# A change to a kernel

A Trainium2 kernel in raw Bass. Each change is traced through the code before it is run; then its result is given, and at the end why.

## The inputs

From the reference program:

~~~python
kernel_name = 'mk_adaln_d2_jaxref_r8_0e26ff'
~~~

The reference program's inputs, by name, type and shape:

~~~text
L0_attn_x: float32 [4, 1024, 128]
L0_attn_W_in: float32 [128, 512]
L0_attn_b_in: float32 [512]
L0_attn_conv_w: float32 [256, 1, 4]
L0_attn_conv_b: float32 [256]
L0_attn_A: float32 [256, 16]
L0_attn_C: float32 [256, 16]
L0_attn_Dp: float32 [256]
L0_attn_W_out: float32 [256, 128]
L0_attn_b_out: float32 [128]
L0_ffn_w_ln1: float32 [128]
L0_ffn_Wq: float32 [128, 1024]
L0_ffn_Wkva: float32 [128, 48]
L0_ffn_Wkvb: float32 [16, 512]
L0_ffn_Wo: float32 [1024, 128]
L0_ffn_w_ln2: float32 [128]
L0_ffn_Wgate: float32 [128, 8]
L0_ffn_expert_bias: float32 [8]
L0_ffn_Wg: float32 [8, 128, 64]
L0_ffn_Wu: float32 [8, 128, 64]
L0_ffn_Wd: float32 [8, 64, 128]
L0_ffn_sWg: float32 [1, 128, 64]
L0_ffn_sWu: float32 [1, 128, 64]
L0_ffn_sWd: float32 [1, 64, 128]
L0_c: float32 [4, 128]
L0_wmod: float32 [128, 768]
L1_attn_Wd_q_w: float32 [128, 64]
L1_attn_Wd_q_b: float32 [64]
L1_attn_Wu_q_w: float32 [64, 128]
L1_attn_Wu_q_b: float32 [128]
L1_attn_Wq_r_w: float32 [64, 128]
L1_attn_Wq_r_b: float32 [128]
L1_attn_Wk_r_w: float32 [128, 128]
L1_attn_Wk_r_b: float32 [128]
L1_attn_Wd_kv_w: float32 [128, 64]
L1_attn_Wd_kv_b: float32 [64]
L1_attn_Wu_k_w: float32 [64, 128]
L1_attn_Wu_k_b: float32 [128]
L1_attn_Wu_v_w: float32 [64, 128]
L1_attn_Wu_v_b: float32 [128]
L1_attn_Wo_w: float32 [128, 128]
L1_attn_Wo_b: float32 [128]
L1_ffn_Wr: float32 [128, 8]
L1_ffn_W1: float32 [8, 128, 512]
L1_ffn_b1: float32 [8, 512]
L1_ffn_W2: float32 [8, 512, 128]
L1_ffn_b2: float32 [8, 128]
L1_ffn_fw1: float32 [128, 512]
L1_ffn_fb1: float32 [512]
L1_ffn_fw2: float32 [512, 128]
L1_ffn_fb2: float32 [128]
L1_c: float32 [4, 128]
L1_wmod: float32 [128, 768]
~~~

## The kernel

This version passes the check below. Parts that the changes do not touch are left out, as marked.

~~~python
import numpy as np
from contextlib import ExitStack, contextmanager
import concourse.bass as bass
from concourse import mybir
F32 = mybir.dt.float32
BF16 = mybir.dt.bfloat16
ALU = mybir.AluOpType
ACT = mybir.ActivationFunctionType
AX = mybir.AxisListType
B, T, D = 4, 1024, 128
N = B * T
E = 256
# ... lines 13 to 15 left out
NG = H // HG
CH = 512
LN_EPS = 1e-5
NEG = -1e30
# ... lines 20 to 33 left out
        ctx.sems = []
# ... lines 35 to 40 left out
def semaphore(nc, ctx, name):
    ctx.sems.append(nc.alloc_semaphore(name))
    return ctx.sems[-1]
def begin(nc, S, A):
    with stage(nc) as ctx:
        def sb(name, shape):
            return ctx.enter_context(nc.sbuf_tensor("b_" + name, shape, F32))
# ... lines 48 to 51 left out
        xc, sq, rows = sb("xc", [D, N]), sb("sq", [D, N]), sb("rows", [D, 128])
        ps = ctx.enter_context(nc.psum_tensor("b_ps", [D, N], F32))
# ... lines 54 to 166 left out
def layernorm(nc, S, l, kind, issue=None, absorb=False):
    shift, scale = 3 * kind, 3 * kind + 1
# ... lines 169 to 171 left out
        rows = ctx.enter_context(nc.sbuf_tensor(f"rows{l}{kind}", [D, 128], F32))
        ps = ctx.enter_context(nc.psum_tensor(f"ps_ln{l}{kind}", [D, N], F32))
# ... lines 174 to 231 left out
def rmsnorm(nc, S, src, dst, weight, name, issue=None):
    with stage(nc) as ctx:
        sq = ctx.enter_context(nc.sbuf_tensor(f"sq_{name}", [D, N], F32))
        rows = ctx.enter_context(nc.sbuf_tensor(f"rows_{name}", [D, 128], F32))
        ps = ctx.enter_context(nc.psum_tensor(f"ps_{name}", [D, N], F32))
        squared, squared_dve, meansq, root, inverted, spread = [semaphore(nc, ctx, f"{name}_{x}") for x in
# ... lines 238 to 270 left out
def recurrent(nc, S, A):
    PAD = 3
    with ExitStack() as outer:
        xconv = outer.enter_context(nc.sbuf_tensor("xconv", [128, 2, N], F32))
        sz = outer.enter_context(nc.sbuf_tensor("sz", [128, 2, N], F32))
# ... lines 276 to 280 left out
        with stage(nc) as ctx:
            ROUNDS, TOLERANCE, STEPS = 6, 1e-5, 64
            xp = ctx.enter_context(nc.sbuf_tensor("xp", [128, 2, B, PAD + T], F32))
# ... lines 284 to 470 left out
                def add(c):
                    for k, b in enumerate(ORDER):
                        dve.wait_ge(out_ready, B * c + k + 1)
                        dve.scalar_tensor_tensor(out=S.xT[:, batch(b, c)], in0=ps_o[b][:, :], scalar=S.mod[:, 0, 2, b:b + 1],
                                                 in1=S.xT[:, batch(b, c)], op0=ALU.mult, op1=ALU.add).then_inc(added, 1)
# ... lines 476 to 481 left out
def latent_weights(nc, ctx, S, A):
    def sb(name, shape):
        return ctx.enter_context(nc.sbuf_tensor("l_" + name, shape, F32))
# ... lines 485 to 489 left out
    W.loaded = semaphore(nc, ctx, "l_weights_loaded")
    W.count = 12
def load_latent_weights(sp, S, A):
    W = S.latent
    for to, x in ((W.WqnT, "Wq_nT"), (W.Wo, "Wo0")):
# ... lines 495 to 497 left out
    for to, x in ((W.Wk, "WkA"), (W.Wl, "Wkv_l"), (W.cos, "cosP"), (W.sin, "sinP"), (W.one_row, "one_row"), (W.mask, "mask_wide"),
                  (W.sums, "sums_of0")):
# ... lines 500 to 505 left out
def latent_scores(nc, S, A, xn):
    R, M, KT, NGR = 16, 17, T // 128, B * NG
    NQ, NOB, NB, PR, NFIRST = 3, 4, 3, 4, 6
    STEPS = [(c, kt, max(c * CH, kt * 128), (c + 1) * CH - max(c * CH, kt * 128)) for c in range(2) for kt in range(4 * c + 4)]
    NI = len(STEPS)
    FIRST = sum(s[0] == 0 for s in STEPS)
    DIAGONAL = [i for i, (c, kt, q0, _) in enumerate(STEPS) if q0 == kt * 128]
    ND = len(DIAGONAL)
    NORM_AT = FIRST
# ... lines 515 to 563 left out
    for n, first, last, lo, hi in edges:
        span = [n * NI + k for k in range(first, last + 1)]
        weight = [STEPS[k % NI][3] + 256 for k in span]
        total, at, share = sum(cost(u) for u in units[lo:hi]), lo, 0
# ... lines 568 to 583 left out
    with stage(nc) as ctx:
        def sb(name, shape, dt=F32):
            return ctx.enter_context(nc.sbuf_tensor("l_" + name, shape, dt))
        def sem(name):
            return semaphore(nc, ctx, "l_" + name)
        W = S.latent
        Wq, Wk, Wl, Wvo, cos, sin, one_row, mask = W.Wq, W.Wk, W.Wl, W.Wvo, W.cos, W.sin, W.one_row, W.mask
        Q = [sb(f"Q{i}", [128, 2, 2, CH]) for i in range(NQ)]
        Qh = [sb(f"Qh{i}", [128, 2, T], BF16) for i in range(2)]
        Ql = [sb(f"Ql{i}", [128, 2, T], BF16) for i in range(2)]
        K = [sb(f"K{i}", [128, T]) for i in range(2)]
        Kh = [sb(f"Kh{i}", [128, T], BF16) for i in range(2)]
        Kl = [sb(f"Kl{i}", [128, T], BF16) for i in range(2)]
        V = [sb(f"V{i}", [128, KT, M]) for i in range(B)]
# ... lines 598 to 605 left out
        m_half, m_neg = sb("m_half", [128, 2, 2, 2, KT]), [sb(f"m_neg{c}", [128, 2, 2, KT // 2]) for c in range(2)]
# ... lines 607 to 610 left out
        rows = sb("rows", [128, 128])
        squared_act, squared_dve, meansq, root, row_inverted, spread, scaled = [
            sem(x) for x in ("squared_act", "squared_dve", "meansq", "root", "row_inverted", "spread", "scaled")]
        cleared, ones_set = sem("cleared"), sem("ones_set")
# ... lines 615 to 617 left out
        st_ready, consumed, selected, pv_done = sem("st_ready"), sem("consumed"), sem("selected"), sem("pv_done")
# ... lines 619 to 627 left out
        def place(u):
# ... lines 629 to 634 left out
        def _(sp):
# ... lines 636 to 648 left out
            def spread_sums(n):
# ... lines 650 to 659 left out
                at = 64 * (n % 2)
# ... lines 661 to 672 left out
        def _(pe):
            def tile(k):
                return ps_t[:, k % NB, :]
            def emit(u):
# ... lines 677 to 681 left out
                if kind == "max":
                    _, n, qt, p, lo, w = unit
# ... lines 684 to 734 left out
            def values(n, i):
                c, kt, q0, w = STEPS[i]
                pe.wait_ge(consumed, slot["s", n, i, 1] + 1)
                if i in DIAGONAL:
                    pe.wait_ge(selected, 2 * (n * ND + DIAGONAL.index(i) + 1))
                if kt == 0 and (n or i):
                    pe.wait_ge(o_kept, 2 * n + c)
                if i == 0 and n % NG == 0:
                    pe.wait_ge(tile_freed, v_tile[n // NG] + 1)
                final = i + 1 == NI or STEPS[i + 1][0] != c
                for j in range(HG):
                    last = pe.matmul(ps_o[32 * j:32 * j + M, q0 - c * CH:CH], V[n // NG][:, kt, :],
                                     P[(2 * (n * NI + i) + j // 2) % PR][:, j % 2, 0:w], start=(kt == 0), stop=final)
                last.then_inc(pv_done, 1)
# ... lines 749 to 765 left out
            def square_sums(b):
# ... lines 767 to 770 left out
                for k in range(4):
                    for c in range(2):
                        h, q, at = 4 * (b // 2) + k, 2 * (b % 2) + c, c * CH + k * 128
# ... lines 774 to 880 left out
        def _(pool):
# ... lines 882 to 909 left out
            for n in range(NGR):
                for i, (c, kt, q0, w) in enumerate(STEPS):
                    if i in DIAGONAL:
                        for p in range(2):
                            e = 2 * (n * NI + i) + p
                            pool.wait_ge(consumed, slot["s", n, i, p] + 1)
                            pool.affine_select(P[e % PR][:, :, 0:128], P[e % PR][:, :, 0:128], [[0, 2], [1, 128]], ALU.is_ge, 0.0,
                                               base=0, channel_multiplier=-1).then_inc(selected, 1)
# ... lines 918 to 926 left out
        def _(dve):
            def scale(b):
# ... lines 929 to 941 left out
            def take(u):
# ... lines 943 to 945 left out
                if kind == "max":
                    _, n, qt, p, lo, w = unit
                    for a in range(2):
                        ps = ps_t[:, (t + a) % NB, 0:w]
                        to = m_half[:, lo // CH, a, p, qt:qt + 1]
# ... lines 951 to 974 left out
            def settle(h):
                tiles = slice(h % 2 * KT // 2, (h % 2 + 1) * KT // 2)
                dve.wait_ge(tile_freed, reduced_by[h])
                if h >= 2:
                    dve.wait_ge(m_turned, h - 1)
                dve.tensor_tensor(m_neg[h % 2][:, :, :, :], m_half[:, 0, :, :, tiles], m_half[:, 1, :, :, tiles], ALU.min).then_inc(m_ready, 1)
            def invert(n):
                dve.wait_ge(flat_loaded, 16 * (n + 1))
                dve.reciprocal(flat[n % 2][:, :], flat[n % 2][:, :]).then_inc(inverted, 1)
# ... lines 984 to 1018 left out
def head_weights(nc, ctx, S, A):
    def sb(name, shape):
        return ctx.enter_context(nc.sbuf_tensor("h_" + name, shape, F32))
# ... lines 1022 to 1025 left out
    W.loaded = semaphore(nc, ctx, "h_weights_loaded")
    W.count = 14
def load_head_weights(sp, S, A):
    W = S.head
    for to, x in ((W.Wd[:, 0, :], "Wd_q"), (W.Wd[:, 1, :], "Wd_kv"), (W.bd[0:64, :], "bd_q"), (W.bd[64:128, :], "bd_kv"),
                  (W.Wu[:, 0, :], "Wq_r1"), (W.Wu[:, 1, :], "Wu_q"), (W.Wk[:, :], "Wk_r1"), (W.Wkv[64:128, 0, :], "Wu_k"), (W.Wkv[64:128, 1, :], "Wu_v"), (W.bv[:, :], "bvG"),
                  (W.cos[:, :], "cos1"), (W.sin[:, :], "sin1"), (W.sums[:, :], "sums_of")):
        sp.dma_start(to, A[x]).then_inc(W.loaded, 16)
    sp.dma_start(W.Wo[:, :, :], A["WoG1"].rearrange("p (g d) -> p g d", g=2)).then_inc(W.loaded, 16)
def head_attention(nc, S, A):
    M, KT, NGR, MP = 9, T // 128, B * NG, 3
    QP, KP = (0, 0, 0, 1, 1, 2), (0, 1, 2, 0, 1, 0)
    D6 = 8 * len(QP)
# ... lines 1039 to 1055 stand in the diff
    for n in range(NGR):
        for i in range(NI):
            if i in TURNS and 2 * n + 1 + TURNS.index(i) < 2 * NGR:
                order.append(("turn", 2 * n + 1 + TURNS.index(i)))
# ... lines 1060 to 1062 left out
    item = {x: k for k, x in enumerate(order)}
    sums1 = nc.dram_tensor("sums1", [NGR, 128, T], F32).ap()
    inv1 = nc.dram_tensor("inverse_sums1", [NGR, HG, T], F32).ap()
    with stage(nc) as ctx:
        def sb(name, shape, dt=F32):
            return ctx.enter_context(nc.sbuf_tensor("h_" + name, shape, dt))
        def sem(name):
            return semaphore(nc, ctx, "h_" + name)
        W = S.head
        Wd, bd, Wk, Wo, bv = W.Wd, W.bd, W.Wk, W.Wo, W.bv
        G = S.heads
        ct, a_, Q, K, V, loads = G.ct, G.a, G.Q, G.K, G.V, G.loads
        bo = sb("bo", [D, B])
        P = [sb(f"P{i}", [128, 2, CH]) for i in range(PR)]
        o = [sb(f"o{i}", [128, T]) for i in range(NOB)]
        packed = [sb(f"packed{i}", [128, T]) for i in range(2)]
        inv = [sb(f"inv{i}", [128, T]) for i in range(2)]
# ... lines 1080 to 1085 stand in the diff
        m_parts = [sb(f"m_parts{c}", [128, HG, MP, KT // 2], BF16) for c in range(2)]
        m_row = [sb(f"m_row{c}", [HG * MP * KT // 2, 128], BF16) for c in range(2)]
        ps_st = [ctx.enter_context(nc.psum_tensor(f"h_ps_st{i}", [128, 2, CH], F32)) for i in range(2)]
        ps_max = ctx.enter_context(nc.psum_tensor("h_ps_max", [128, NB, CH], F32))
        ps_o = ctx.enter_context(nc.psum_tensor("h_ps_o", [128, CH], F32))
        cleared, bias_made, bias_read = sem("cleared"), sem("bias_made"), sem("bias_read")
        st_ready, consumed, pv_done, queries_made = sem("st_ready"), sem("consumed"), sem("pv_done"), sem("queries_made")
        mixed, squared, row_inverted, shifted = [sem(x) for x in ("mixed", "squared", "row_inverted", "shifted")]
        max_ready, reduced, m_made, m_chain, m_split, m_turned = [
            sem(x) for x in ("max_ready", "reduced", "m_made", "m_chain", "m_split", "m_turned")]
# ... lines 1096 to 1107 left out
        @block.sync
        def _(sp):
            def load(n):
                if n >= NBUF:
# ... lines 1112 to 1117 stand in the diff
                    lo, count = 64 * (j % 2) + D6, MP * KT // 2
                    sp.dma_start(Q[n % NBUF][lo:lo + MP, j // 2, c * CH:(c + 1) * CH].rearrange("x (k c) -> x k c", c=128),
                                 m_row[c][j * count:(j + 1) * count, :]).then_inc(m_landed[c], 16)
            def fetch_sums(n):
                sp.wait_ge(o_kept, 2 * n + 2)
                sp.dma_start(sums1[n], o[n % NOB][:, :]).then_inc(sums_stored, 16)
# ... lines 1124 to 1127 left out
            def spread_sums(n):
# ... lines 1129 to 1131 left out
                if n >= 2 * NG:
                    sp.wait_ge(normed, 2 * (n // NG - 1))
                    sp.wait_ge(consumed, item["out", n // NG - 2, 1] + 1)
                if n:
                    sp.wait_ge(o_packed, 16 * n)
                at = 32 * (n % NG)
# ... lines 1138 to 1143 stand in the diff
                place_maxima(n, 1)
                if n % NG < 2 and n // NG + 1 < B:
                    sp.wait_ge(consumed, item[("ka", "x")[n % NG], n // NG + 1, 1] + 1)
                    swap_rows(sp, S, 1 - n % NG)
# ... lines 1148 to 1154 stand in the diff
                    load(n + 2)
                if n + 1 < NGR:
                    place_maxima(n + 1, 0)
                if n == NGR - 5:
                    sp.wait_ge(mixed, (B - 1) * MIX)
# ... lines 1160 to 1164 left out
        def _(pe):
            def free_slot(x):
                if x >= 2:
                    pe.wait_ge(consumed, x - 1)
                return ps_st[x % 2]
            def product(key):
                kind, b, c = key
# ... lines 1172 to 1178 stand in the diff
                elif kind == "x":
                    pe.wait_ge(consumed, item["ct", b, c] + 1)
                    last = keys_beside_queries(pe, S, to, c)
                else:
                    last = values_beside_queries(pe, S, to, c, queries_made)
                last.then_inc(st_ready, 1)
            def output(key):
                _, b, c = key
# ... lines 1187 to 1197 stand in the diff
                    rows = slice(64 * a, 64 * a + D6)
                    pe.matmul(ps_max[:, (t + a) % NB, :], Q[n % NBUF][rows, p, qt * 128:(qt + 1) * 128],
                              K[n % NBUF][rows, p, lo:lo + CH], start=True, stop=True).then_inc(max_ready, 1)
            def turn(h):
                to = free_slot(item["turn", h])
# ... lines 1203 to 1205 left out
            def scores(n, i, p):
                c, kt = i // KT, i % KT
                to = free_slot(item["s", n, i, p])
# ... lines 1209 to 1215 left out
            def values(n, i):
                kt, b, g = i % KT, n // NG, n % NG
                pe.wait_ge(consumed, item["s", n, i, 1] + 1)
                if kt == 0 and (n or i):
                    pe.wait_ge(o_kept, 2 * n + i // KT)
                for j in range(HG):
                    last = pe.matmul(ps_o[32 * j:32 * j + M, :], V[b % 2][:, kt, g * HG + j, :],
                                     P[(2 * (n * NI + i) + j // 2) % PR][:, j % 2, :], start=(kt == 0), stop=(kt == KT - 1))
                last.then_inc(pv_done, 1)
            def normalise(kind, b, half):
                to = free_slot(item[kind, b])[:, :, :].rearrange("p a c -> p (a c)")
                pieces = range(2 * half, 2 * half + 2)
                if kind == "center":
                    last = center_batch(pe, S, to, b, (half,))
                elif kind == "rows":
                    pe.wait_ge(squared, b - 1)
                    last = batch_rows(pe, S, to, sq[b % 2], pieces)
                else:
                    pe.wait_ge(row_inverted, b - 1)
                    last = batch_spread(pe, S, to, rows[b % 2], pieces)
                if half:
                    last.then_inc(st_ready, 1)
            def idle_products(count):
                for _ in range(count):
                    pe.matmul(ps_o[:, 0:128], S.ident[:, :], W.cos[:, 0:128], start=True, stop=True)
# ... lines 1241 to 1247 stand in the diff
                  .then_inc(spread_last, 1)
            def out_last(c, last):
                cols = slice(c * CH, (c + 1) * CH)
                if last:
                    pe.wait_ge(normed_last, 2 * (c + 1))
                    pe.matmul(ps_max[:, 1 + c, :], Wo[:, 1, :], o[(NGR - 1) % NOB][:, cols], start=False, stop=True).then_inc(out_made, 1)
                else:
                    pe.wait_ge(normed, 2 * B)
                    pe.matmul(ps_max[:, 1 + c, :], Wo[0:96, 0, :], packed[(B - 1) % 2][0:96, cols], start=True, stop=False)
            def ln_center(to, b, c):
                pe.matmul(to, S.center[:, :], S.xT[:, batch(b, c)], start=True, stop=True).then_inc(ln_made, 1)
            def ln_center_early(b, c):
                k = 2 * b + c
# ... lines 1261 to 1267 stand in the diff
                q, h = 2 * (b % 2) + c, 4 * (b // 2)
                for k in range(4):
                    last = pe.matmul(to[32 * q:32 * q + 32, 0:128], S.mean_sel[:, h + k, :], ln_sq[b][:, c * CH + k * 128:c * CH + (k + 1) * 128],
                                     start=(start and k == 0), stop=(stop and k == 3))
                return last
            def ln_spread_rows(to, b):
                for k in range(4):
                    for c in range(2):
                        q, h = 2 * (b % 2) + c, 4 * (b // 2) + k
                        last = pe.matmul(to[:, c * CH + k * 128:c * CH + (k + 1) * 128], S.spread[32 * q:32 * q + 32, h, :],
                                         rows[b // 3][32 * q:32 * q + 32, :], start=True, stop=True)
                last.then_inc(ln_spread, 1)
# ... lines 1280 to 1286 stand in the diff
                    normalise(*NORM_AT[u], 0)
                elif u - 1 in NORM_AT:
                    normalise(*NORM_AT[u - 1], 1)
                else:
                    idle_products(2)
# ... lines 1292 to 1325 stand in the diff
                        out_last(0, False)
                        out_last(0, True)
                    if n == NGR - 1 and i in LN_AT:
# ... lines 1329 to 1334 left out
            pe.wait_ge(consumed, len(order))
# ... lines 1336 to 1365 left out
        def _(act):
            def evict(key):
                kind, b, c = key
                x, cols = item[key], slice(c * CH, (c + 1) * CH)
                ps = ps_st[x % 2][:, :, :].rearrange("p a c -> p (a c)")
# ... lines 1371 to 1377 stand in the diff
                elif kind == "x":
                    move_keys_queries(act, S, ps, c, consumed)
                elif kind == "y":
                    act.wait_ge(queries_made, 2 * (b - 1) + c + 1)
                    move_values_queries(act, S, ps, b, c, consumed)
                else:
                    if b:
                        act.wait_ge(joined, 2 * b)
                    act.activation(moved[:, cols], ps[:, 0:CH], ACT.Identity, bias=bo[:, b:b + 1], scale=S.mod[:, 1, 2, b:b + 1]).then_inc(consumed, 1)
# ... lines 1387 to 1456 left out
        def _(pool):
# ... lines 1458 to 1468 left out
            def split(h):
# ... lines 1470 to 1479 left out
                pool.tensor_tensor(part[:, :, 2, :], rest[:, :, :], part[:, :, 1, :], ALU.subtract).then_inc(m_split, 1)
            split(0)
            for n in range(NGR):
# ... lines 1483 to 1490 left out
                    join(n // NG - 1)
                if n % NG == 0 and b < B:
                    mix_turn(pool, S, b, 1, mixed, (b - 1) * MIX)
                if n % NG == 1 and b < B:
                    pool.wait_ge(consumed, item["x", b, 1] + 1)
                    mix_split(pool, S, b, 1, mixed, (b - 1) * MIX)
                if n + 1 < NGR:
                    split(2 * n + 2)
                if n % NG == 1 and b < B:
                    mix_turn(pool, S, b, 0, mixed, (b - 1) * MIX)
                    pool.wait_ge(consumed, item["y", b, 1] + 1)
            for c in range(2):
                norm(B - 1, c)
        @block.vector
        def _(dve):
            dve.wait_ge(W.loaded, 16 * W.count)
# ... lines 1507 to 1511 left out
            def invert(n):
                dve.wait_ge(flat_loaded, 16 * (n + 1))
                dve.reciprocal(flat[n % 2][:, :], flat[n % 2][:, :]).then_inc(inverted, 1)
            def normalise(kind, b):
                if kind == "rows":
                    dve.wait_ge(consumed, item[kind, b] + 1)
                    dve.reciprocal(rows[b % 2][0:64, :], rows[b % 2][0:64, :]).then_inc(row_inverted, 1)
                elif kind == "spread":
                    dve.wait_ge(st_ready, item[kind, b] + 1)
                    dve.scalar_tensor_tensor(out=S.hT[:, batch(b)], in0=xc[b % 2][:, :], scalar=S.mod[:, 1, 1, b:b + 1],
                                             in1=ps_st[item[kind, b] % 2][:, :, :].rearrange("p a c -> p (a c)"),
# ... lines 1523 to 1529 stand in the diff
            def divide_last(c):
                n, cols = NGR - 1, slice(c * CH, (c + 1) * CH)
                dve.wait_ge(spread_last, c + 1)
                if c == 0:
                    dve.wait_ge(normed, 2 * (B - 1))
                dve.reciprocal(inv[B % 2][:, cols], ps_max[:, 0, :]).then_inc(normed_last, 1)
                dve.wait_ge(normed_last, 2 * c + 1)
                dve.tensor_tensor(o[n % NOB][:, cols], o[n % NOB][:, cols], inv[B % 2][:, cols], ALU.mult).then_inc(normed_last, 1)
# ... lines 1538 to 1540 left out
            def ln_move(b, c):
# ... lines 1542 to 1544 left out
                dve.tensor_copy(S.hT[:, batch(b, c)], ps_max[:, 2, :]).then_inc(ln_moved, 1)
                dve.wait_ge(ln_moved, 2 * b + c + 1)
                dve.tensor_tensor(ln_sq[b][:, c * CH:(c + 1) * CH], S.hT[:, batch(b, c)], S.hT[:, batch(b, c)], ALU.mult).then_inc(ln_squared_early, 1)
            def ln_scale(k, b, ps):
# ... lines 1549 to 1568 stand in the diff
            divide_last(0)
            for c in range(2):
                ln_move(1, c)
            join_last(0)
# ... lines 1573 to 1584 left out
NT = N // 128
X = 8
def route_weights(nc, ctx, S):
    W = S.route = State()
    W.Wg, W.bias, W.number = [ctx.enter_context(nc.sbuf_tensor("r0_" + x, [D, n], F32)) for x, n in (("W", 32), ("bias", X), ("number", X))]
    W.loaded = semaphore(nc, ctx, "r0_loaded")
    W.count = 5
# ... lines 1592 to 1598 left out
def route(nc, S, A, src, comb):
    name = "r0_"
    with stage(nc) as ctx:
        def sb(n, shape, dt=F32):
            return ctx.enter_context(nc.sbuf_tensor(name + n, shape, dt))
        def sem(n):
            return semaphore(nc, ctx, name + n)
        W = S.route
        Wg, bias, number, loaded = W.Wg, W.bias, W.number, W.loaded
# ... lines 1608 to 1616 left out
        parts = sb("parts", [128, NT, 3, X], BF16)
        ps_x = ctx.enter_context(nc.psum_tensor(name + "ps_x", [128, 2, CH], F32))
        ps_s = ctx.enter_context(nc.psum_tensor(name + "ps_s", [128, 2, CH], F32))
        ps = ctx.enter_context(nc.psum_tensor(name + "ps", [128, NT // B, 128], F32))
# ... lines 1621 to 1682 left out
        def _(dve):
# ... lines 1684 to 1689 left out
            def over(x):
# ... lines 1691 to 1720 left out
            link(dve.tensor_copy(parts[:, :, 1, :], rest[:, :, :]))
            link(dve.tensor_tensor(parts[:, :, 2, :], rest[:, :, :], parts[:, :, 1, :], ALU.subtract))
            dve.drain().then_inc(weighed, 1)
def head_state(nc, ctx, S):
# ... lines 1725 to 1731 stand in the diff
    G.u, G.ct = [W2[:, k * T:(k + 1) * T] for k in range(2)], W2[:, 2 * T:3 * T]
    G.parts = [W2[:, 3 * T:3 * T + 3 * T // 2].bitcast(BF16).rearrange("p (x t) -> p x t", x=3), sb("parts1", [128, 3, T], BF16)]
# ... lines 1734 to 1744 stand in the diff
        eng.dma_start(G.b[u][k:128:4, :], G.a[u][k ^ 2:128:4, :]).then_inc(G.swapped[u], 16)
# ... lines 1746 to 1752 stand in the diff
    eng.wait_ge(done, at + 2)
    eng.tensor_tensor(a[:, :], a[:, :], t[:, :], ALU.add).then_inc(done, 1)
# ... lines 1755 to 1773 stand in the diff
    to, parts, at = (G.q1, G.k1)[u][b], G.parts[u], 0
    for k in (3, 2, 1):
        part = parts[:, 0:k, :] if u else parts[:, 3 - k:4 - k, :].broadcast_to([128, k, T])
        eng.dma_start(to[at:at + k].rearrange("n p t -> p n t"), part).then_inc((G.q_stored, G.k_stored)[u], 16)
        at += k
def load_part(eng, S, n, u):
    G = S.heads
    eng.wait_ge((G.q_stored, G.k_stored)[u], 48 * (n // NG + 1))
    src, to = (G.q1, G.k1)[u][n // NG], (G.Q, G.K)[u][n % G.NBUF]
    for a in range(2):
        row = (n % NG) * 32 + 16 * a
        eng.dma_start(to[64 * a:64 * a + 48, :, :].rearrange("x p t -> x (p t)"),
                      src[:, row:row + 16, :].rearrange("n (r p) t -> n r (p t)", p=2)).then_inc(G.loads[n % G.NBUF], 16)
def keys_beside_queries(pe, S, ps, c):
    G, W, cols = S.heads, S.head, slice(c * CH, (c + 1) * CH)
# ... lines 1789 to 1791 left out
    G, W, cols = S.heads, S.head, slice(c * CH, (c + 1) * CH)
    pe.matmul(ps[:, CH:2 * CH], W.Wu[:, 1, :], G.ct[0:64, cols], start=True, stop=True).then_inc(queries_made, 1)
    for t in range(4):
        last = pe.matmul(ps[:, t * 128:(t + 1) * 128], G.ct[64:128, c * CH + t * 128:c * CH + (t + 1) * 128], W.Wkv[64:128, 1, :],
                         start=True, stop=True)
    return last
def move_keys_queries(act, S, ps, c, freed):
    G, cols = S.heads, slice(c * CH, (c + 1) * CH)
# ... lines 1800 to 1802 left out
    G, cols = S.heads, slice(c * CH, (c + 1) * CH)
    act.activation(G.V[b % 2][:, c * 4:c * 4 + 4, :, 0:8], ps[:, 0:CH].rearrange("p (k h d) -> p k h d", h=H, d=8), ACT.Identity)
    act.activation(G.u[0][:, cols], ps[:, CH:2 * CH], ACT.Identity, bias=S.vec("Wu_q_b")).then_inc(freed, 1)
def center_batch(pe, S, ps, b, halves=range(2)):
    for c in halves:
        last = pe.matmul(ps[:, c * CH:(c + 1) * CH], S.center[:, :], S.xT[:, batch(b, c)], start=True, stop=True)
    return last
def batch_rows(pe, S, ps, sq, pieces=range(4)):
# ... lines 1811 to 1815 left out
def batch_spread(pe, S, ps, rows, pieces=range(4)):
# ... lines 1817 to 1821 left out
def gated_weights(nc, ctx, S):
    NP = X // 2
    def sb(name, shape, dt=F32):
        return ctx.enter_context(nc.sbuf_tensor("g_" + name, shape, dt))
# ... lines 1826 to 1830 left out
    W.loaded = semaphore(nc, ctx, "g_loaded")
    W.count = 6
def load_gated_weights(sp, S, A):
    W = S.gated
    for to, x in ((W.Wg, "Wg"), (W.Wu, "Wu")):
# ... lines 1836 to 1840 left out
def gated_experts(nc, S, A, xn, comb):
    NC = N // CH
    NP = X // 2
    STEPS = NC * NP
    W, G, HW = S.gated, S.heads, S.head
    shift, scale = 0, 1
    guests = []
    for b in range(2):
        at = (2 * b + 2) * NP
# ... lines 1850 to 1855 left out
    for at, x, b in guests:
        calls.setdefault(at, []).append((x, b))
    with stage(nc) as ctx:
        def sb(name, shape, dt=F32):
            return ctx.enter_context(nc.sbuf_tensor("g_" + name, shape, dt))
        def sem(name):
            return semaphore(nc, ctx, "g_" + name)
        def psum(name, count=2):
            return [ctx.enter_context(nc.psum_tensor(f"g_{name}{i}", [128, CH], F32)) for i in range(count)]
        act_g, prod = [[sb(f"{x}{i}", [128, CH]) for i in range(2)] for x in ("act", "prod")]
        xc, sq, rows = sb("xc", [D, T]), sb("sq", [D, T]), sb("rows", [D, 128])
# ... lines 1867 to 1870 left out
        guest_ready, guest_freed, queries_made, squared, inverted, shifted, mixed = [
# ... lines 1872 to 1874 left out
        def _(pool):
            for i in range(2):
                pool.memset(G.V[i][:, :, :, 8:9], 1.0).then_inc(G.ones_set, 1)
            pool.wait_ge(G.ones_set, 2)
            for i in range(G.NBUF):
                pool.memset(G.K[i][32:64, :, :], 1.0).then_inc(G.ones_set, 1)
                pool.memset(G.K[i][96:128, :, :], 1.0).then_inc(G.ones_set, 1)
            pool.wait_ge(G.ones_set, 2 * G.NBUF + 2)
            pool.memset(S.zero[:, :], 0.0).then_inc(S.zero_set, 1)
            pool.wait_ge(HW.loaded, 16 * HW.count)
            for u in (1, 0):
# ... lines 1886 to 1891 stand in the diff
            clear_rows(sp, S)
            sp.wait_ge(G.ones_set, 2 * G.NBUF + 2)
# ... lines 1894 to 1902 stand in the diff
        @block.tensor
        def _(pe):
            def up(x):
# ... lines 1906 to 2009 left out
        def _(dve):
# ... lines 2011 to 2030 left out
            def invert(b):
                dve.wait_ge(guest_freed, index["rows", b] + 1)
                dve.reciprocal(rows[0:64, :], rows[0:64, :]).then_inc(inverted, 1)
# ... lines 2034 to 2051 left out
def row_scratch(nc, ctx, S):
    S.y_rows = nc.dram_tensor("y_rows", [2 * N + X * CAP, D], F32).ap()
    S.zero = ctx.enter_context(nc.sbuf_tensor("zero", [128, T], F32))
    S.rows_cleared, S.zero_set = semaphore(nc, ctx, "rows_cleared"), semaphore(nc, ctx, "zero_set")
    S.rows_count = 2 * N // T
# ... lines 2057 to 2060 left out
def capacity_weights(nc, ctx, S):
    def sb(name, shape):
        return ctx.enter_context(nc.sbuf_tensor("c_" + name, shape, F32))
# ... lines 2064 to 2066 left out
    W.loaded, W.fb_loaded, W.experts_loaded = [semaphore(nc, ctx, "c_" + x) for x in ("loaded", "fb_loaded", "experts_loaded")]
# ... lines 2068 to 2079 left out
def capacity_experts(nc, S, A):
# ... lines 2081 to 2088 left out
    ITEMS = [("fb", c) for c in range(NEARLY)] + [("e", e) for e in range(X)] + [("fb", c) for c in range(NEARLY, NC)]
    item = {x: k for k, x in enumerate(ITEMS)}
    x_rows = nc.dram_tensor("x_rows", [N, D], F32).ap()
    f_mask = nc.dram_tensor("f_mask", [1, N], BF16).ap()
    with stage(nc) as ctx:
        def sb(name, shape, dt=F32):
            return ctx.enter_context(nc.sbuf_tensor("c_" + name, shape, dt))
        def psum(name):
            return ctx.enter_context(nc.psum_tensor("c_" + name, [128, CH], F32))
        def sem(name):
            return semaphore(nc, ctx, "c_" + name)
        C = S.capacity
        W1, W2, Wr, b2, table, loaded, fb_loaded, experts_loaded = C.W1, C.W2, C.Wr, C.b2, C.table, C.loaded, C.fb_loaded, C.experts_loaded
        number, first, behind, iota, tokens, spill, start = [table[:, lo:lo + n] for lo, n in (
            (0, X), (X, X), (2 * X, 128), (2 * X + 128, 128), (2 * X + 256, 2 * KN), (2 * X + 384, ST), (2 * X + 384 + ST, 1))]
        ones = sb("ones", [128, NT])
        rows = sb("rows", [128, NT * D])
        G = rows[:, 0:ST * D].rearrange("p (j d) -> p j d", d=D)
# ... lines 2107 to 2115 left out
        elig, count, over, slot = [sb(x, [128, X, NT]) for x in ("elig", "count", "over", "slot")]
        base, s, rest = sb("base", [128, X]), sb("s", [128, 2, NT]), sb("rest", [128, 2, NT])
# ... lines 2118 to 2129 left out
        set_, rows_turned, rows_kept, rows_stored = [sem(x) for x in ("set", "rows_turned", "rows_kept", "rows_stored")]
# ... lines 2131 to 2163 left out
        def _(pe):
# ... lines 2165 to 2213 left out
            def invert(q):
                if q == 0:
                    pe.wait_ge(rows_kept, NT // 4)
                    pe.wait_ge(weighted, NV - 2)
                pe.wait_ge(hot_made, q + 1)
                for m in range(q * KN // NBLK, (q + 1) * KN // NBLK):
                    last = pe.matmul(ps_t[0][:, 0:NV * ST], hot_p[:, m, :], J[:, m, :, :].rearrange("p v j -> p (v j)"), start=(m == 0), stop=(m == KN - 1))
                last.then_inc(inverted, 1)
# ... lines 2222 to 2484 left out
    S = State()
    with ExitStack() as ctx:
        S.xT = ctx.enter_context(nc.sbuf_tensor("xT_sb", [D, N], F32))
        S.hT = ctx.enter_context(nc.sbuf_tensor("hT", [D, N], F32))
        S.vecs = ctx.enter_context(nc.sbuf_tensor("vecs_sb", [D, NVEC], F32))
        S.mod = ctx.enter_context(nc.sbuf_tensor("mod", [D, 2, 6, B], F32))
        S.mean = ctx.enter_context(nc.sbuf_tensor("mean_mat", [D, D], F32))
        S.mean_sel = ctx.enter_context(nc.sbuf_tensor("mean_sel_sb", [D, 8, 32], F32))
        S.spread = ctx.enter_context(nc.sbuf_tensor("spread_sb", [D, 8, D], F32))
        S.ident = ctx.enter_context(nc.sbuf_tensor("ident_sb", [D, D], F32))
        S.ident_bf = ctx.enter_context(nc.sbuf_tensor("ident_bf", [D, D], BF16))
        S.center = ctx.enter_context(nc.sbuf_tensor("center_mat", [D, D], F32))
        S.eps = ctx.enter_context(nc.sbuf_tensor("eps", [D, 1], F32))
# ... lines 2498 to 2611 left out
~~~

## The check

Each version is built for the chip and then run in the instruction-level simulator with its race detector on. The run must end, and the outputs must be finite and agree with the reference within bounds. A version can fail by a data race, a semaphore race, a deadlock, NaN or inf, wrong values, a read of memory that it has not written, or a refusal by the build. The simulator fills memory that was never written with NaN and refuses most reads of bytes that still belong to an earlier tile.

## Change 1, to the kernel above

~~~diff
--- before.py
+++ after.py
@@ -1039,17 +1039,44 @@
     NI, NPAIR = 2 * KT, KT * HG
     HALF = NPAIR // 2
     LEAD, TURNS, INVERT_AT = 8, (6, 14), 8
-    NB, PR, NBUF, NOB, NLOAD, MIX = 3, 4, 4, 4, 4, 16
+    NB, PR, NBUF, NOB, NLOAD, MIX, DMIX = 3, 4, 4, 4, 4, S.heads.MIX, S.heads.DMIX
+    DIFFERENCES = {5: (2, 0), 7: (3, 0), 13: (6, 0)}
     PROJECT = [(x, c) for x in ("ka", "ct", "x", "y") for c in range(2)]
-    AT, SKIP = {}, set()
+    AT = {}
     for b in range(1, B):
         for k, (x, c) in enumerate(PROJECT):
             AT[(b - 1) * NG + k // 4, (1, 3, 9, 11)[k % 4]] = (x, b, c)
-            SKIP.add(((b - 1) * NG + k // 4, (5, 7, 13, 15)[k % 4]))
     for b in range(B - 1):
-        SKIP |= {((b + 1) * NG + g, i) for g in (2, 3) for i in (5,)}
         AT[(b + 1) * NG + 2, 2] = ("out", b, 0)
         AT[(b + 1) * NG + 3, 2] = ("out", b, 1)
+    for n in range(NGR - 1):
+        for i, (qt, p) in DIFFERENCES.items():
+            AT[n, i] = ("d", n + 1, 4 * qt + 2 * p)
+    pairs, plan = [], {}
+    for n in range(NGR):
+        pairs += [(n, u) for u in range(NPAIR) if not (n and (u // 4, u // 2 % 2) in DIFFERENCES.values() and u % 2)]
+    number = {x: k for k, x in enumerate(pairs)}
+    behind = {("d", n, u): number[n, u] for n, u in pairs if ("d", n, u) in AT.values()}
+    before = {}
+    for k, key in enumerate(key for _, key in sorted(AT.items()) if key[0] == "d"):
+        before[key] = k
+    settled = {(n, c): number[n, NPAIR // 2 * (c + 1) - 1 if (n, NPAIR // 2 * (c + 1) - 1) in number else NPAIR // 2 * (c + 1) - 2] + 1
+               for n in range(NGR) for c in range(2)}
+    given = HALF + LEAD
+    for n in range(NGR):
+        until = number.get((n + 1, 0), len(pairs)) + (HALF + LEAD - len(DIFFERENCES) + 1 if n + 1 < NGR else 0)
+        steps = range(NI) if n + 1 < NGR else range(4)
+        places = []
+        for i in steps:
+            places.append((n, i, "first" if (n, i - 1) in AT else "second"))
+            places.append((n, i, "third"))
+            if (n, i) in AT:
+                places.append((n, i, "fourth"))
+        first = given
+        for k, place in enumerate(places):
+            upto = first + -(-(until - first) * (k + 1) // len(places))
+            plan[place] = range(given, upto)
+            given = upto
     NORM = [(x, b) for x in ("center", "rows", "spread") for b in (2, 3)]
     NORM_AT = {2 * k: x for k, x in enumerate(NORM)}
     order = NORM + [("turn", 0)]
@@ -1080,6 +1107,8 @@
         xc, sq, rows = o[NOB - 2:], inv, [sb(f"rows{b}", [D, 128]) for b in range(2)]
         flat = [sb(f"flat{i}", [128, HG * T // 128]) for i in range(2)]
         moved = sb("moved", [D, T])
+        G.Kd = [sb(f"Kd{i}", [128, 2, CH], BF16) for i in range(2)]
+        above = [S.zero[:, :].rearrange("p (a c) -> p a c", a=2), sb("above", [128, 2, CH])[:, :, :]]
         m_half = sb("m_half", [128, 2, HG, KT])
         m_neg = [sb(f"m_neg{c}", [128, HG, KT // 2]) for c in range(2)]
         m_rest = [sb(f"m_rest{c}", [128, HG, KT // 2]) for c in range(2)]
@@ -1112,6 +1141,8 @@
                     sp.wait_ge(pv_done, (n - NBUF + 1) * NI)
                 load_part(sp, S, n, 1)
                 load_part(sp, S, n, 0)
+                sp.wait_ge(consumed, max([item[x] for x in item if x[0] == "d" and x[1] == n - 2], default=-1) + 1)
+                load_difference(sp, S, n)
             def place_maxima(n, c):
                 sp.wait_ge(consumed, item["turn", 2 * n + c] + 1)
                 for j in range(HG):
@@ -1138,6 +1169,7 @@
                 sp.dma_start(inv[n // NG % 2][at:at + 32, :], inv1[n].unsqueeze(1).broadcast_to([HG, 8, T])).then_inc(inv_loaded, 16)
                 sp.dma_start(packed[n // NG % 2][at:at + 32, :], sums1[n].rearrange("(j r) t -> j r t", r=32)[:, 0:8, :]).then_inc(o_packed, 16)
             place_maxima(0, 0)
+            load_difference(sp, S, 1)
             for n in range(NGR):
                 if n:
                     fetch_sums(n - 1)
@@ -1148,7 +1180,8 @@
                 if n:
                     spread_sums(n - 1)
                 if n % NG == 1 and n // NG + 1 < B:
-                    keep_parts(sp, S, n // NG + 1, 1, mixed, n // NG * MIX + MIX // 2)
+                    keep_parts(sp, S, n // NG + 1, 1, mixed, n // NG * MIX + DMIX - 4)
+                    keep_difference(sp, S, n // NG + 1, mixed, n // NG * MIX + DMIX)
                 if n % NG == 2 and n // NG + 1 < B:
                     keep_parts(sp, S, n // NG + 1, 0, mixed, n // NG * MIX + MIX)
                 if n + 2 < NGR:
@@ -1172,7 +1205,15 @@
                 to = free_slot(item[key])[:, :, :].rearrange("p a c -> p (a c)")
                 if kind == "ka" and b >= 2:
                     pe.wait_ge(shifted, b - 1)
-                if kind == "ct":
+                if kind == "d":
+                    n, qt, p = b, c // 4, c // 2 % 2
+                    pe.wait_ge(loads[n % NBUF], 16 * NLOAD * (n // NBUF + 1))
+                    pe.wait_ge(G.kd_loads[n % 2], 32 * ((n + 1) // 2))
+                    for a in range(2):
+                        rows = slice(64 * a, 64 * a + D6)
+                        last = pe.matmul(to[:, a * CH:(a + 1) * CH], Q[n % NBUF][rows, p, qt * 128:(qt + 1) * 128], G.Kd[n % 2][rows, p, :],
+                                         start=True, stop=True)
+                elif kind == "ct":
                     last = pe.matmul(to[:, 0:CH], Wd[:, :, :].rearrange("d x i -> d (x i)"), S.hT[:, batch(b, c)], start=True, stop=True)
                 elif kind == "ka":
                     last = pe.matmul(to[:, 0:CH], Wk[:, :], S.hT[:, batch(b, c)], start=True, stop=True)
@@ -1187,11 +1228,12 @@
                 to = free_slot(item[key])
                 pe.wait_ge(normed, 2 * (b + 1))
                 pe.matmul(to[:, 0, :], Wo[:, 0, :], packed[b % 2][:, c * CH:(c + 1) * CH], start=True, stop=True).then_inc(st_ready, 1)
-            def maxima(n, u):
+            def maxima(k):
+                n, u = pairs[k]
                 if u == 0:
                     pe.wait_ge(loads[n % NBUF], 16 * NLOAD * (n // NBUF + 1))
                 qt, p, lo = u // 4, (u // 2) % 2, (u % 2) * CH
-                t = 2 * (n * NPAIR + u)
+                t = 2 * k
                 if t + 2 > NB:
                     pe.wait_ge(reduced, t + 2 - NB)
                 for a in range(2):
@@ -1241,7 +1283,7 @@
             def spread_last_sums(c):
                 pe.wait_ge(o_kept, 2 * (NGR - 1) + c + 1)
                 if c == 0:
-                    pe.wait_ge(reduced, 2 * NPAIR * NGR)
+                    pe.wait_ge(reduced, 2 * len(pairs))
                 else:
                     pe.wait_ge(normed_last, 2)
                 pe.matmul(ps_max[:, 0, :], W.sums[:, :], o[(NGR - 1) % NOB][:, c * CH:(c + 1) * CH], start=True, stop=True)\
@@ -1261,7 +1303,7 @@
                 if k:
                     pe.wait_ge(ln_moved, k)
                 else:
-                    pe.wait_ge(reduced, 2 * NPAIR * NGR)
+                    pe.wait_ge(reduced, 2 * len(pairs))
                     pe.wait_ge(joined, 2 * (B - 2))
                 ln_center(ps_max[:, 2, :], b, c)
             def ln_mean_rows(to, b, c, start, stop):
@@ -1280,7 +1322,7 @@
             pe.wait_ge(W.loaded, 16 * W.count)
             pe.matmul(ps_o[:, 0:1], Wo[:, 0, :], bv[:, 0:1], start=True, stop=True).then_inc(bias_made, 1)
             for u in range(HALF):
-                maxima(0, u)
+                maxima(u)
                 if u == 0:
                     pe.wait_ge(cleared, 1)
                 if u in NORM_AT:
@@ -1292,34 +1334,28 @@
             idle_products(12)
             turn(0)
             for u in range(HALF, HALF + LEAD):
-                maxima(0, u)
+                maxima(u)
                 idle_products(2)
-            pairs = iter(range(HALF + LEAD, NGR * NPAIR))
-            def next_maxima():
-                v = next(pairs, None)
-                if v is not None:
-                    maxima(v // NPAIR, v % NPAIR)
+            def next_maxima(n, i, place):
+                for k in plan.get((n, i, place), ()):
+                    maxima(k)
             for n in range(NGR):
                 for i in range(NI):
                     if i in TURNS and 2 * n + 1 + TURNS.index(i) < 2 * NGR:
                         turn(2 * n + 1 + TURNS.index(i))
                     key = AT.get((n, i))
-                    follows = (n, i - 1) in AT
                     scores(n, i, 0)
-                    if follows:
-                        next_maxima()
+                    next_maxima(n, i, "first")
                     scores(n, i, 1)
-                    if not follows and (n, i) not in SKIP:
-                        next_maxima()
+                    next_maxima(n, i, "second")
                     if n + i:
                         values(n if i else n - 1, (i - 1) % NI)
-                    next_maxima()
+                    next_maxima(n, i, "third")
                     if key and key[0] == "out":
                         output(key)
-                        next_maxima()
                     elif key:
                         product(key)
-                        next_maxima()
+                    next_maxima(n, i, "fourth")
                     if n == NGR - 1 and i == KT + 1:
                         spread_last_sums(0)
                     if n == NGR - 1 and i == NI - 3:
@@ -1371,7 +1407,13 @@
                 act.wait_ge(st_ready, sum(k[0] != "turn" for k in order[:x]) + 1)
                 if b >= 2 and kind in ("ka", "x", "y"):
                     act.wait_ge(mixed, MIX * (b - 1))
-                if kind == "ct":
+                if kind == "d":
+                    if before[key] == 0:
+                        act.wait_ge(S.rows_cleared, 16 * S.rows_count)
+                    elif before[key] >= 2:
+                        act.wait_ge(reduced, 2 * [behind[x] for x in before if before[x] == before[key] - 2][0] + 2)
+                    act.activation(above[before[key] % 2].rearrange("p a c -> p (a c)"), ps, ACT.Relu).then_inc(consumed, 1)
+                elif kind == "ct":
                     act.activation(ct[:, cols], ps[:, 0:CH], ACT.Identity, bias=bd[:, 0:1]).then_inc(consumed, 1)
                 elif kind == "ka":
                     act.activation(a_[1][:, cols], ps[:, 0:CH], ACT.Identity, bias=S.vec("Wk_r_b")).then_inc(consumed, 1)
@@ -1523,7 +1565,7 @@
                                              op0=ALU.mult, op1=ALU.mult).then_inc(consumed, 1)
             def settle(n, c):
                 h, tiles = 2 * n + c, slice(c * KT // 2, (c + 1) * KT // 2)
-                dve.wait_ge(reduced, 2 * NPAIR * n + 2 * HALF * (c + 1))
+                dve.wait_ge(reduced, 2 * settled[n, c])
                 if h >= 2:
                     dve.wait_ge(m_split, h - 1)
                 dve.tensor_tensor(m_neg[c][:, :, :], m_half[:, 0, :, tiles], m_half[:, 1, :, tiles], ALU.min).then_inc(m_made, 1)
@@ -1549,20 +1591,32 @@
                 dve.wait_ge(ln_spread, k + 1)
                 dve.scalar_tensor_tensor(out=S.hT[:, batch(b)], in0=S.hT[:, batch(b)], scalar=S.mod[:, 1, 4, b:b + 1],
                                          in1=ps, op0=ALU.mult, op1=ALU.mult).then_inc(ln_scaled, 1)
-            for n in range(NGR):
-                for u in range(NPAIR):
-                    qt, p, half = u // 4, (u // 2) % 2, u % 2
-                    if n >= 2 and u == INVERT_AT:
-                        invert(n - 2)
-                    for a in range(2):
-                        t = 2 * (n * NPAIR + u) + a
-                        dve.wait_ge(max_ready, t + 1)
-                        dve.tensor_reduce(m_half[:, half, 2 * p + a, qt:qt + 1], ps_max[:, t % NB, :], AX.X, ALU.max, negate=True)\
-                           .then_inc(reduced, 1)
-                    if n == 0 and u - 3 in NORM_AT:
-                        normalise(*NORM_AT[u - 3])
-                    if u % HALF == HALF - 1:
-                        settle(n, u // HALF)
+            for k, (n, u) in enumerate(pairs):
+                qt, p, half = u // 4, (u // 2) % 2, u % 2
+                if n >= 2 and u == INVERT_AT:
+                    invert(n - 2)
+                d = item.get(("d", n, u))
+                for a in range(2):
+                    t, to = 2 * k + a, m_half[:, half, 2 * p + a, qt:qt + 1]
+                    if d is not None and a == 0:
+                        dve.wait_ge(consumed, d + 1)
+                    dve.wait_ge(max_ready, t + 1)
+                    if d is None:
+                        dve.tensor_reduce(to, ps_max[:, t % NB, :], AX.X, ALU.max, negate=True).then_inc(reduced, 1)
+                    else:
+                        over = above[before["d", n, u] % 2][:, a, :]
+                        dve.tensor_tensor_reduce(out=over, in0=ps_max[:, t % NB, :], in1=over, scale=-1.0, scalar=-NEG,
+                                                 op0=ALU.add, op1=ALU.min, accum_out=to).then_inc(reduced, 1)
+                if n == 0 and u - 3 in NORM_AT:
+                    normalise(*NORM_AT[u - 3])
+                for c in range(2):
+                    if k + 1 == settled[n, c]:
+                        settle(n, c)
+                        if n == 0:
+                            for qt, p in DIFFERENCES.values():
+                                if qt // (KT // 2) == c:
+                                    dve.wait_ge(m_made, c + 1)
+                                    dve.memset(m_half[:, 1, 2 * p:2 * p + 2, qt:qt + 1], -NEG)
             invert(NGR - 2)
             for c in range(2):
                 ln_move(0, c)
@@ -1725,7 +1779,7 @@
     def sb(name, shape, dt=F32):
         return ctx.enter_context(nc.sbuf_tensor("h_" + name, shape, dt))
     G = S.heads = State()
-    G.KT, G.NBUF, G.MIX = T // 128, 4, 16
+    G.KT, G.NBUF, G.MIX, G.DMIX = T // 128, 4, 21, 13
     W1 = S.capacity.W1[:, :, :, :].rearrange("p e f i -> p (e f i)")
     W2 = S.capacity.W2[:, :, :, :].rearrange("p e f i -> p (e f i)")
     G.a, G.b = [[W1[:, k * T:(k + 1) * T] for k in (2 * x, 2 * x + 1)] for x in range(2)]
@@ -1734,11 +1788,13 @@
     G.Q = [sb(f"Q{i}", [128, 2, T], BF16) for i in range(G.NBUF)]
     G.K = [sb(f"K{i}", [128, 2, T], BF16) for i in range(G.NBUF)]
     G.V = [sb(f"V{i}", [128, G.KT, H, 9]) for i in range(2)]
-    G.ones_set, G.q_stored, G.k_stored = [semaphore(nc, ctx, "h_" + x) for x in ("ones_set", "q_stored", "k_stored")]
+    G.ones_set, G.q_stored, G.k_stored, G.kd_stored = [semaphore(nc, ctx, "h_" + x) for x in ("ones_set", "q_stored", "k_stored", "kd_stored")]
+    G.kd_loads = [semaphore(nc, ctx, f"h_kd_loads{i}") for i in range(2)]
     G.loads = [semaphore(nc, ctx, f"h_loads{i}") for i in range(G.NBUF)]
     G.swapped = [semaphore(nc, ctx, f"h_swapped{i}") for i in range(2)]
     G.q1 = nc.dram_tensor("q1_parts", [B, 6, 128, T], BF16).ap()
     G.k1 = nc.dram_tensor("k1_parts", [B, 6, 128, T], BF16).ap()
+    G.kd1 = nc.dram_tensor("kd1_parts", [B, 6, 128, CH], BF16).ap()
 def swap_rows(eng, S, u):
     G = S.heads
     for k in range(4):
@@ -1746,7 +1802,7 @@
 def mix_turn(eng, S, b, u, done, base):
     G, W = S.heads, S.head
     a, t = G.a[u], G.b[u]
-    at = base + (1 - u) * (G.MIX // 2)
+    at = base + (1 - u) * G.DMIX
     eng.wait_ge(G.swapped[u], 64 * (b + 1))
     eng.tensor_tensor(a[:, :], a[:, :], W.cos[:, :], ALU.mult).then_inc(done, 1)
     eng.tensor_tensor(t[:, :], t[:, :], W.sin[:, :], ALU.mult).then_inc(done, 1)
@@ -1755,19 +1811,53 @@
 def mix_split(eng, S, b, u, done, base):
     G = S.heads
     a, w, parts = G.a[u], G.u[u], G.parts[u]
-    at = base + (1 - u) * (G.MIX // 2)
+    at = base + (1 - u) * G.DMIX
     eng.wait_ge(done, at + 3)
     eng.tensor_tensor(a[:, :], a[:, :], w[:, :], ALU.add).then_inc(done, 1)
+    at += 4
+    if u:
+        eng.wait_ge(done, at)
+        eng.tensor_tensor(G.b[1][:, 0:CH], a[:, CH:T], a[:, 0:CH], ALU.subtract).then_inc(done, 1)
+        at += 1
     if b:
         eng.wait_ge((G.q_stored, G.k_stored)[u], 48 * b)
-    eng.wait_ge(done, at + 4)
+    if u == 0:
+        eng.wait_ge(G.kd_stored, 48 * (b + 1))
+    eng.wait_ge(done, at)
     eng.tensor_copy(parts[:, 0, :], a[:, :]).then_inc(done, 1)
-    eng.wait_ge(done, at + 5)
+    eng.wait_ge(done, at + 1)
     eng.tensor_tensor(a[:, :], a[:, :], parts[:, 0, :], ALU.subtract).then_inc(done, 1)
-    eng.wait_ge(done, at + 6)
+    eng.wait_ge(done, at + 2)
     eng.tensor_copy(parts[:, 1, :], a[:, :]).then_inc(done, 1)
-    eng.wait_ge(done, at + 7)
+    eng.wait_ge(done, at + 3)
     eng.tensor_tensor(parts[:, 2, :], a[:, :], parts[:, 1, :], ALU.subtract).then_inc(done, 1)
+def mix_split_difference(eng, S, b, done, base):
+    G = S.heads
+    d, parts, at = G.b[1][:, 0:CH], G.parts[0], base + 9
+    if b:
+        eng.wait_ge(G.q_stored, 48 * b)
+    eng.wait_ge(done, at)
+    eng.tensor_copy(parts[:, 0, 0:CH], d).then_inc(done, 1)
+    eng.wait_ge(done, at + 1)
+    eng.tensor_tensor(d, d, parts[:, 0, 0:CH], ALU.subtract).then_inc(done, 1)
+    eng.wait_ge(done, at + 2)
+    eng.tensor_copy(parts[:, 1, 0:CH], d).then_inc(done, 1)
+    eng.wait_ge(done, at + 3)
+    eng.tensor_tensor(parts[:, 2, 0:CH], d, parts[:, 1, 0:CH], ALU.subtract).then_inc(done, 1)
+def keep_difference(eng, S, b, done, count):
+    G = S.heads
+    eng.wait_ge(done, count)
+    at = 0
+    for k in (3, 2, 1):
+        eng.dma_start(G.kd1[b][at:at + k].rearrange("n p t -> p n t"), G.parts[0][:, 0:k, 0:CH]).then_inc(G.kd_stored, 16)
+        at += k
+def load_difference(eng, S, n):
+    G = S.heads
+    eng.wait_ge(G.kd_stored, 48 * (n // NG + 1))
+    for a in range(2):
+        row = (n % NG) * 32 + 16 * a
+        eng.dma_start(G.Kd[n % 2][64 * a:64 * a + 48, :, :].rearrange("x p t -> x (p t)"),
+                      G.kd1[n // NG][:, row:row + 16, :].rearrange("n (r p) t -> n r (p t)", p=2)).then_inc(G.kd_loads[n % 2], 16)
 def keep_parts(eng, S, b, u, done, count):
     G = S.heads
     eng.wait_ge(done, count)
@@ -1886,6 +1976,8 @@
                 mix_turn(pool, S, 0, u, mixed, 0)
                 pool.wait_ge(guest_freed, index[("y1", "x1")[u], 0] + 1)
                 mix_split(pool, S, 0, u, mixed, 0)
+                if u:
+                    mix_split_difference(pool, S, 0, mixed, 0)
         @block.sync
         def _(sp):
             load_head_weights(sp, S, A)
@@ -1894,9 +1986,10 @@
             for u in (1, 0):
                 sp.wait_ge(guest_freed, index[("x1", "ka")[u], 0] + 1)
                 swap_rows(sp, S, u)
-            keep_parts(sp, S, 0, 1, mixed, G.MIX // 2)
+            keep_parts(sp, S, 0, 1, mixed, G.DMIX - 4)
             load_part(sp, S, 0, 1)
             load_part(sp, S, 1, 1)
+            keep_difference(sp, S, 0, mixed, G.DMIX)
             keep_parts(sp, S, 0, 0, mixed, G.MIX)
             load_part(sp, S, 0, 0)
             load_part(sp, S, 1, 0)
~~~

### Trace

1. The diff, hunk by hunk.
- Constants: MIX and DMIX now come from `S.heads`; DIFFERENCES, "d" entries in AT, `pairs`, `number`, `behind`, `before`, `settled` and `plan` are new; SKIP goes.
- Tiles: `G.Kd` (2 of [128, 2, CH] BF16), `above` (S.zero and a new [128, 2, CH]).
- sync: `load_difference` in `load(n)` and at the start; `keep_parts` waits at DMIX - 4; `keep_difference` added, waiting at DMIX.
- PE: a "d" product in ps_st; `maxima(k)` indexed by pair; reduced totals become `2 * len(pairs)`; maxima issued by plan.
- ACT: a "d" evict with Relu into `above`.
- DVE: `settle` uses `settled`; the reduce loop gains `tensor_tensor_reduce` and a memset of m_half.
- `head_state`: MIX 16 to 21, DMIX 13, semaphores kd_stored and kd_loads, DRAM kd1.
- `mix_turn`, `mix_split`: the u = 0 offset becomes DMIX; u = 1 gains a subtract into `G.b[1]`; u = 0 waits on kd_stored.
- New functions `mix_split_difference`, `keep_difference`, `load_difference`.
- `gated_experts`: pool calls `mix_split_difference` after u = 1; sync calls `keep_difference`.

2. DVE algebra. For (qt, p) in {(2,0), (3,0), (6,0)} the odd pair is dropped. The low half product plus Relu of the difference product equals max(low, high), since Kd holds high minus low. `scale=-1.0`, add, then min from 1e30 gives minus the maximum, matching `negate=True`. The unused m_half[:, 1] entry is memset to 1e30, so the min in `settle` ignores it. For n = 0 all 32 pairs run, and the memset comes after `dve.wait_ge(m_made, c + 1)`. The values agree.

3. `above` buffers. S.zero is the source for clearing rows; the first "d" evict has `act.wait_ge(S.rows_cleared, 16 * S.rows_count)`. A later one, index k, waits for reduced at the pair behind index k - 2, which was the last reader of that buffer. DVE reads after `dve.wait_ge(consumed, d + 1)`. This closes on the printed waits, each a wait on a completion increment.

4. Kd partitions. The matmul takes `rows = slice(64 * a, 64 * a + D6)`, with D6 = 48. `load_difference` writes 64a to 64a + 48, two DMAs of 16, so kd_loads[n % 2] grows by 32 per group. For n = 1 the wait is 32 * 1; for n = 2 it is 32 * 1 on index 0 (n = 0 is never loaded); for n = 3 it is 64. These match the loads. Rows 48 and up are not read from Kd.

5. Mixed counts in `gated_experts`, b = 0. u = 1: `mix_turn` gives 3; `mix_split` gives the add (4), the subtract (5), then copy, subtract, copy, subtract (9). `mix_split_difference` has `at = base + 9` and adds four: 13. u = 0: `mix_turn` has at = 13, ends at 16; `mix_split` adds 1 + 4, ending at 21 = MIX. sync waits 9 for the k parts, 13 for the difference, 21 for the q parts. The u = 0 split overwrites parts[0] only after kd_stored reaches 48, which `keep_difference` supplies before that point in sync's order. The stage is consistent for batch 0.

6. Does `head_attention` make the same sequence for b = 1, 2, 3? Its pool block is printed with the kernel:
`mix_turn(pool, S, b, 1, mixed, (b - 1) * MIX)` at n % NG == 0; at n % NG == 1 `mix_split(pool, S, b, 1, mixed, (b - 1) * MIX)`, then `split(2 * n + 2)`, then `mix_turn(pool, S, b, 0, mixed, (b - 1) * MIX)`.
No call to `mix_split_difference` stands between them. Could the diff add one? The hunks around are `-1371,7 +1407,13` and `-1523,7 +1565,7`; after the first the offset is 42, and 1523 + 42 = 1565, so nothing between changes. The lines left out there, 1387 to 1456, 1458 to 1468, 1470 to 1479, 1483 to 1490 and 1507 to 1511, are older than the function, and it is new in this diff. So it is called only in `gated_experts`.

7. Run for b = 1, base 0, with mixed fresh in this stage. At n = 0: three increments, mixed = 3. At n = 1 `mix_split` with u = 1: `eng.wait_ge(done, at + 3)` is 3, then 4; the wait at 4 passes, 5; k_stored >= 48 already holds from batch 0; the waits at 5, 6, 7, 8 pass; mixed = 9.
Next `mix_turn` with u = 0: `at = base + (1 - u) * G.DMIX` = 13. Its two multiplies, if swapped[0] comes, raise mixed to 11. Then `eng.wait_ge(done, at + 2)` waits for 15. The pool queue is in order, and its next increment lies behind that wait.

8. Can another engine add the missing four? `mixed` counts only what is passed as `done` to the mix functions, and those printed run on the pool. On sync at n = 1: `keep_parts(..., DMIX - 4)` waits 9 and passes; `keep_difference(..., DMIX)` waits 13 with mixed at 11 at most. sync stops there as well, so no later `load` is issued. The deficit is 4 exactly, the four increments of the uncalled function. Nothing behind the pool's wait can rescue this, in the lines left out either: the pool is blocked there and executes nothing more.

9. Does the hang reach the end of the run? With pool stopped inside n = 1, no further `split` runs, so m_split stops; `settle` waits `m_split, h - 1` and stops DVE, and PE then stops on `reduced`. ACT for b = 2 also waits `mixed, MIX * (b - 1)` = 21. Everything jams.

10. Remaining places. The plan must place a "d" product ahead of its pair without starving ps_max; the loop that builds `order` is partly left out, so this is not settled. If it failed it would jam as well. Space: Kd adds 4 KiB and `above` 4 KiB per partition; the total cannot be formed from the printed lines. The PSUM tiles are unchanged.

11. Weighing. Batch 0 is served, so the stage is entered properly. The missing call for batches 1 to 3 is certain on any schedule: pool waits for 15 with 11, and sync for 13. No race or value fault in the printed lines comes earlier. The forecast is a deadlock in the head attention, in group 1.

Verdict before the run: it deadlocks (chance of passing: 3 in 100).

### Result

The version deadlocked.

~~~text
DeadlockException: Deadlock detected!
simulate(): machine quiescent with 53 timeline(s) still parked — deadlock:
  core 0 I-13638: parked on SemWait { wait: SyncWait { sync_type: semaphore, id: 125, ant_name: Some("h_mixed"), wait_mode: sem_ge_imm, wait_value: Some(13), wait_reg: None }, receive_overhead_ns: 0 }
  core 0 I-14933: parked on SemWait { wait: SyncWait { sync_type: semaphore, id: 139, ant_name: Some("h_m_landed0"), wait_mode: sem_ge_imm, wait_value: Some(192), wait_reg: None }, receive_overhead_ns: 29 }
  core 0 I-19347: parked on SemWait { wait: SyncWait { sync_type: semaphore, id: 121, ant_name: Some("h_st_ready"), wait_mo
~~~

## Trying a fix

Steps 6 to 8 found it: `h_mixed` at 13 is sync's wait in `keep_difference`, and `h_m_landed0` at 192 (64 per group) needs `place_maxima(2, 0)`, queued behind it. The third entry is cut. Batches 1 to 3 need their four difference increments before `mix_turn` with u = 0.

~~~diff
--- before.py
+++ after.py
@@ -1537,4 +1537,5 @@
                     pool.wait_ge(consumed, item["x", b, 1] + 1)
                     mix_split(pool, S, b, 1, mixed, (b - 1) * MIX)
+                    mix_split_difference(pool, S, b, mixed, (b - 1) * MIX)
                 if n + 1 < NGR:
                     split(2 * n + 2)
~~~

Each batch now counts 9, 13, 16 and 21, so both parked waits can pass. The new call waits for `q_stored` at 48 * b, which the previous batch supplied, so `parts[0]` is free and no cycle arises. The sync wait at 13 also keeps the next `swap_rows` off `G.b[1]`. The remaining risk is a fault in later groups or in left-out lines that the hang hid; the plan's counts look sound. Chance of passing: 85 in 100.

The patched version passed the check.

The run confirms that the missing call was the deadlock's cause and that no fault in later groups trips the check; the patched version was not run on a chip. The patch cures the fault: the added call makes the four steps, and with them the parts that `keep_difference` stores. It keeps all of the change. Its place before `split(2 * n + 2)` was the only one tried. No other printed call site lacks the step.

## Why change 1 failed

The code decides it: a wait for a count passes only when that many increments have been made, whichever calls make them. Before the change, each batch gave 16 increments from `mix_turn` and `mix_split` alone, in both stages, and sync waited for MIX // 2 and MIX.

The Trainium skill's page on debugging hangs names an unsatisfiable set of semaphore waits as a cause of hangs, so a chip would hang too.

The trace in hindsight. Steps 6 and 7 decided it, and they hold: the missing call, then a count of 11 at most against waits for 13 and 15. Step 8 holds too: the message shows the sync queue's wait. The pool's wait for 15 is not in the visible part of the message and stands on the code.

Step 9 is right that everything jams, but its chain by way of `settle` is not what the code and the message point to. The pool runs `split(4)` before it parks; with the splits before it that makes five, and `settle(3, 0)` asks for no more. The pairs that `plan` gives to the steps of groups 0 and 1 end inside group 2. The visible wait on `h_m_landed0` is for group 2's maxima, which the parked sync queue never issues. The line of that wait is left out, but by its count it belongs to the scores of group 2, before any pair of group 3 is issued.

The last sentence of step 4 holds only within each half of 64 partitions: rows 64 to 111 of `G.Kd` are read.

Step 6 rested partly on lines left out, closed by the hunk offsets and by the function being new; the patch adds the call there. Step 10 left the plan and the space open. The patched version differs from the failing one only by that call, so its pass settles both under the check. The runs showed no second fault.

To carry over. When a helper that feeds a counter is added or gains steps, and the counts that others wait for are raised to match, check every call site that feeds the counter, the loop over later batches as well as the first batch's stage, and recount the increments up to each wait.
